# A change to a kernel

A Trainium2 kernel in raw Bass. Each change is traced through the code before it is run; then its result is given, and at the end why.

## The inputs

The reference program's inputs, by name, type and shape:

~~~text
x: float32 [4, 256, 256]
ctx_1024: float32 [4, 256, 128]
g_xattn: float32 [2]
g_ffn: float32 [2]
L0_xattn_Wq: float32 [128, 128]
L0_xattn_bq: float32 [128]
L0_xattn_Wk: float32 [128, 128]
L0_xattn_bk: float32 [128]
L0_ffn_gate_w: float32 [1408, 256]
L0_ffn_down_w: float32 [256, 704]
L0_ffn_gate_norm_w: float32 [256]
L0_ffn_down_norm_w: float32 [704]
L1_xattn_Wq: float32 [256, 2048]
L1_xattn_Wk: float32 [128, 2048]
L1_xattn_Wv: float32 [128, 2048]
L1_xattn_Wo: float32 [2048, 256]
L1_xattn_gq: float32 [128]
L1_xattn_gk: float32 [128]
L1_ffn_gate_w: float32 [64, 256]
L1_ffn_gu_w: float32 [64, 128, 256]
L1_ffn_dp_w: float32 [64, 256, 64]
L1_ffn_sh_gate_w: float32 [64, 256]
L1_ffn_sh_up_w: float32 [64, 256]
L1_ffn_sh_down_w: float32 [256, 64]
L1_ffn_sh_gate1_w: float32 [1, 256]
~~~

## The kernel

This version passes the check below. Parts that the changes do not touch are left out, as marked.

~~~python
from contextlib import ExitStack
import concourse.bass as bass
from concourse import mybir
F32 = mybir.dt.float32
F32R = mybir.dt.float32r
BF16 = mybir.dt.bfloat16
ALU = mybir.AluOpType
ACT = mybir.ActivationFunctionType
AX = mybir.AxisListType
P = 128
BATCH, SEQ, HID, CDIM = 4, 256, 256, 128
TOK = BATCH * SEQ
TILES = TOK // P
KH = HID // P
# ... lines 15 to 22 left out
EPAIRS = EXPERTS // 2
# ... lines 24 to 30 left out
def flamingo_kernel(nc, x_tok, ctx_tok, ctxT, qk0, bias0, gains, gate_wT, down_wT, down_tail,
                    norm_g1, norm_g2, gqk, head_qk, head_vo, router_w, expert_w, shared_w,
                    shared_down, outT, w_rows):
    with ExitStack() as ctx:
# ... lines 35 to 38 left out
        pairs = [ctx.enter_context(nc.psum_tensor(f"bank{2 * i}", [P, 2, 512], F32)) for i in range(4)]
        bank = [pairs[i // 2][:, i % 2, :] for i in range(8)]
# ... lines 41 to 54 left out
        tg = sb("tg", [P, 4])
# ... lines 56 to 110 left out
        l_hvo, l_out = [sem("l_hvo0"), sem("l_hvo1")], sem("l_out")
# ... lines 112 to 198 left out
        inter_hi, inter_lo = sd("inter_hi", [P, 2, 512], F32R), sd("inter_lo", [P, 2, 512], F32R)
        s_hi, s_lo = sd("s_hi", [P, KH, 2, EI], F32R), sd("s_lo", [P, KH, 2, EI], F32R)
        sdn_hi, sdn_lo = sd("sdn_hi", [P, HID], F32R), sd("sdn_lo", [P, HID], F32R)
        xT_end = sd("xT_end", [P, KH, TOK])
        final = sd("final", [P, 2, 2, 512])
# ... lines 204 to 212 left out
        t_G, t_U, t_SU, t_W, t_D, t_F, a_silu, a_Ihi, a_Ehi, v_mul1, v_mul2, v_Ilo, v_Elo, v_out = (sem(n) for n in (
            "t_G", "t_U", "t_SU", "t_W", "t_D", "t_F", "a_silu", "a_Ihi", "a_Ehi", "v_mul1", "v_mul2", "v_Ilo", "v_Elo",
            "v_out"))
        GB, UB = 6, 7
        ACC = [[0, 4], [1, 5]]
# ... lines 218 to 222 left out
        def bank4(i):
            return bank[i][:, :].rearrange("p (a n) -> p a n", a=2)
# ... lines 225 to 230 left out
        e_hi, e_lo = front_hi, front_lo
# ... lines 232 to 234 left out
        def split_mm(pe, out, l_hi, l_lo, r_hi_, r_lo_, start, stop):
            pe.matmul(out, l_hi, r_hi_, start=start, stop=False, skip_group_check=True)
            pe.matmul(out, l_hi, r_lo_, start=False, stop=False, skip_group_check=True)
            return pe.matmul(out, l_lo, r_hi_, start=False, stop=stop, skip_group_check=True)
        @block.sync
        def _(sp):
# ... lines 241 to 303 left out
            sp.wait_ge(t_K, GROUPS)
            for q in range(2):
                spread_rows(q, q, 0)
            sp.wait_ge(t_Y, 2 * (GROUPS - PAIRS + 4))
            load_expert(3, 3)
            for q in range(2, 4):
                spread_rows(q, q, 0)
            def first_half(q, r):
                sp.wait_ge(v_Elo, q - 5)
                load_expert(r, q)
                sp.wait_ge(v_mul2, q - 3)
                spread_rows(r, q, 0)
            for q in range(4, 6):
                sp.wait_ge(g_Elo, q - 3)
                load_expert(q - 4, q)
                sp.wait_ge(v_mul2, q - 3)
                spread_rows(q - 4, q, 0)
            for q in range(6, 24):
                first_half(q, q % 4)
            keep_rows(1)
            def move_x(a, b):
                to = xT_end[32 * (b % 4):32 * (b % 4) + 32, b // 4, :].rearrange("p (t n) -> p t n", t=TILES)
                sp.dma_start(to[:, :, 32 * a:32 * a + 32],
                             x_blocks[32 * a:32 * a + 32, :, 32 * b:32 * b + 32]).then_inc(l_xT, 16)
            for q in range(24, EPAIRS):
                first_half(q, q % 4)
                if q >= EPAIRS - 4:
                    sp.wait_ge(v_xT, 4)
                    move_x(q % 4, 0)
            def second_half(e, r):
                sp.wait_ge(v_Elo, e + (EPAIRS - 5))
                load_expert(r, e)
                sp.wait_ge(v_mul2, e + (EPAIRS - 3 if isinstance(e, int) and e < 4 else EPAIRS - 1))
                spread_rows(r, e, 1)
            for e in range(16):
                second_half(e, e % 4)
                if e < 12:
                    move_x(2 * e % 4, 1 + e // 2)
                    move_x(2 * e % 4 + 1, 1 + e // 2)
                else:
                    move_x(e % 4, 7)
            with sp.Fori(4, EPAIRS // 4 - 1) as i:
                for r in range(4):
                    second_half(i * 4 + r, r)
            for hb in range(2):
                sp.wait_ge(v_out, hb + 1)
                sp.dma_start(outT[hb, :, 0:512], final[:, hb, 0, :]).then_inc(l_out, 16)
            for e in range(EPAIRS - 4, EPAIRS):
                second_half(e, e % 4)
            for hb in range(2):
                sp.wait_ge(v_out, 2 + hb + 1)
                sp.dma_start(outT[hb, :, 512:1024], final[:, hb, 1, :]).then_inc(l_out, 16)
            sp.wait_ge(l_out, 64)
        @block.gpsimd
        def _(pool):
            pool.memset(ident[:, :], 0.0).then_inc(pool_const, 1)
            pool.memset(ones[:, :], 1.0).then_inc(pool_const, 1)
            pool.memset(minus_half[:, :], -0.5).then_inc(pool_const, 1)
            pool.memset(minus_magic[:, :], -MAGIC).then_inc(pool_const, 1)
            pool.wait_ge(pool_const, 4)
            pool.affine_select(out=ident[:, :], in_=ident[:, :], compare_op=ALU.not_equal, fill=1.0, base=0,
                               pattern=[[-1, P]], channel_multiplier=1).then_inc(pool_const, 1)
            def power(asked, k, src, dst, n, done):
                pool.wait_ge(asked, k + 1)
                pool.tensor_tensor(dst, src, minus_half[:, 0:n], ALU.pow).then_inc(done, 1)
            def both_w(p):
                pool.wait_ge(l_hqk[p % 2], (p // 2) * 16 + 16)
                link_g(pool, pool.tensor_scalar(w_hi(p), raw[:, p % 2, :], 1.0, 0.0, ALU.mult, ALU.add))
                pool.tensor_tensor(w_lo(p), raw[:, p % 2, :], f(w_hi(p)), ALU.subtract).then_inc(g_Wlo, 1)
            def low_w(p, piece):
                c = slice(piece * 2 * P, (piece + 1) * 2 * P)
                pool.wait_ge(a_Whi, p)
                pool.tensor_tensor(w_lo(p)[:, c], raw[:, p % 2, c], f(w_hi(p)[:, c]),
                                   ALU.subtract).then_inc(g_Wlo, 1)
            def root_0(b):
                c = slice(2 * b, 2 * b + 2)
                pool.wait_ge(v_pw1, b + 1)
                pool.tensor_scalar(negm[:, c], mv[:, c, 0], -1.0, 0.0, ALU.mult, ALU.add)
                link_g(pool, pool.tensor_scalar(vare[:, c], mv[:, c, 1], 1.0, EPS, ALU.mult, ALU.add))
                pool.tensor_tensor(rstd[:, c], vare[:, c], minus_half[:, 0:2], ALU.pow).then_inc(g_pw1, 1)
            def root_1(b):
                c = slice(2 * b, 2 * b + 2)
                pool.wait_ge(v_pw2, b + 1)
                link_g(pool, pool.tensor_scalar(tinyB[:, 0, c], mv[:, c, 1], 1.0 + EPS, EPS * EPS, ALU.mult, ALU.add))
                pool.tensor_tensor(tinyB[:, 1, c], tinyB[:, 0, c], minus_half[:, 0:2], ALU.pow).then_inc(g_pw2, 1)
            def root_2(b):
                c = slice(2 * b, 2 * b + 2)
                pool.wait_ge(a_h1, 2 * b + 2)
                link_g(pool, pool.tensor_scalar(tinyB[:, 5, c], sumh[:, c], 1.0 / INTER, EPS, ALU.mult, ALU.add))
                pool.tensor_tensor(tinyB[:, 6, c], tinyB[:, 5, c], minus_half[:, 0:2], ALU.pow).then_inc(g_pw3, 1)
            def root_3(b):
                c = slice(2 * b, 2 * b + 2)
                pool.wait_ge(v_pw4, b + 1)
                pool.tensor_scalar(negm[:, c], mv[:, c, 0], -1.0, 0.0, ALU.mult, ALU.add)
                link_g(pool, pool.tensor_scalar(vare[:, c], mv[:, c, 1], 1.0, EPS, ALU.mult, ALU.add))
                pool.tensor_tensor(rstd[:, c], vare[:, c], minus_half[:, 0:2], ALU.pow).then_inc(g_pw4, 1)
            def scale_gain(gain, loaded):
                pool.wait_ge(loaded, 16)
                pool.tensor_scalar(gain[:, :], gain[:, :], GAIN, 0.0, ALU.mult, ALU.add).then_inc(g_gain, 1)
            def scale_back_1(b):
                c = slice(2 * b, 2 * b + 2)
                pool.wait_ge(v_sc1, b + 1)
                if b == 0:
                    pool.wait_ge(v_abs, 1)
                    pool.tensor_scalar(wsk[:, 0:1], wsc[:, 0:1], 1.0 / (127.0 * GAIN), 0.0, ALU.mult, ALU.add)
# ... lines 409 to 411 left out
            def scale_back_2(b):
                c = slice(2 * b, 2 * b + 2)
                pool.wait_ge(v_sc2, b + 1)
                if b == 0:
                    pool.wait_ge(v_abs, 2)
                    pool.wait_ge(a_tg, 1)
                    pool.tensor_scalar(wsk[:, 1:2], wsc[:, 1:2], 1.0 / (127.0 * GAIN), tg[:, 2:3], ALU.mult, ALU.mult)
# ... lines 419 to 421 left out
            def normalise_0(b):
                pool.wait_ge(g_pw1, b + 1)
                for i in range(2 * b, 2 * b + 2):
                    pool.tensor_scalar(u[:, i, :], x[:, i, :], negm[:, i:i + 1], rstd[:, i:i + 1], ALU.add,
                                       ALU.mult).then_inc(g_u0, 1)
            def normalise_1(b):
                pool.wait_ge(g_pw4, b + 1)
                for i in range(2 * b, 2 * b + 2):
                    pool.tensor_scalar(u[:, i, :], x[:, i, :], negm[:, i:i + 1], rstd[:, i:i + 1], ALU.add,
                                       ALU.mult).then_inc(g_u1, 1)
            def round_gate(k):
                pool.wait_ge(v_wsi, 1)
                pool.tensor_scalar(gate_raw[:, k, :], gate_raw[:, k, :], wsi[:, 0:1], MAGIC, ALU.mult,
                                   ALU.add).then_inc(g_gr, 1)
# ... lines 436 to 521 left out
            def shared_gate(half):
                pool.wait_ge(a_wexp, 2 * half + 2)
                wait(pool, t_wk, half)
                link_g(pool, pool.tensor_scalar(shg[:, :], shg[:, :], 0.5, 0.5, ALU.mult, ALU.add))
                link_g(pool, pool.tensor_scalar(shcat[:, :, 0].bitcast(F32R), shg[:, :], 1.0, 0.0, ALU.mult, ALU.add))
                pool.tensor_tensor(shcat[:, :, 1].bitcast(F32R), shg[:, :], shcat[:, :, 0],
                                   ALU.subtract).then_inc(g_sg, 1)
            for g in range(GROUPS):
# ... lines 530 to 566 left out
                if g in (27, 29):
                    pool.wait_ge(a_Ehi, q + 1)
                    pool.tensor_tensor(e_lo[:, q, :], e_raw(q), f(e_hi[:, q, :]),
# ... lines 570 to 582 left out
        def _(pe):
# ... lines 584 to 602 left out
            def query_key(i, h, bk):
                pe.matmul(bank[bk][:, :], wqk0[:, i, :], ctxT_raw[:, h * 512:(h + 1) * 512],
                          start=True, stop=True).then_inc(t_qkA, 1)
            def warm():
                pe.wait_ge(pool_const, 2)
                for _ in range(8):
                    pe.matmul(bank[4][:, 0:P], ones[:, :], ones[:, :], start=True, stop=True)
# ... lines 610 to 635 left out
            def sum_abs(parts, bk):
                pe.wait_ge(a_abs, parts[-1] + 1)
                for c in parts:
                    mm = pe.matmul(bank[bk][:, 0:1], ones[:, :], absum[:, c:c + 1], start=c == parts[0],
                                   stop=c == parts[-1], skip_group_check=True)
                mm.then_inc(t_abs, 1)
            def turn_q1(i, bk):
                pe.wait_ge(v_r1, i + 1)
                for k in range(KH):
                    mm = pe.transpose(bank[bk][:, k * P:(k + 1) * P], w1[:, i, k * P:(k + 1) * P], ident[:, :])
                mm.then_inc(t_q1, 1)
            def half_up(i, c0, done):
                for c in (c0, c0 + 1):
                    for k in range(KH):
                        mm = pe.matmul(bank[c][:, 0:HALF], qT[:, i % 2, k, :],
# ... lines 651 to 661 left out
            def turn_q2(i, bk):
                pe.wait_ge(v_r2, i + 1)
                for k in range(KI):
                    n = P if k < 5 else TAIL
                    to, c = bk + k // 4, k % 4
                    mm = pe.transpose(bank[to][0:n, c * P:(c + 1) * P], w2[:, i, k * P:k * P + n], ident[:, :])
                mm.then_inc(t_q2, 1)
            def down(i, bk2):
                pe.wait_ge(a_q2, i + 1)
                for k in range(KI):
                    n = P if k < 5 else TAIL
                    mm = pe.matmul(bank[bk2][:, HID:2 * HID], hT[0:n, i % 2, k, :], down_t[0:n, k, :],
                                   start=k == 0, stop=k == KI - 1)
                mm.then_inc(t_y2, 1)
            def project(out, lhs_hi, lhs_lo, c, p, w0, k, last):
                return split_mm(pe, out, lhs_hi[:, c:c + P], lhs_lo[:, c:c + P], w_hi(p)[:, w0:w0 + 256],
# ... lines 678 to 716 left out
            def scores(n):
                pe.wait_ge(v_Qlo, n + 1)
                pe.wait_ge(v_Klo, n + 1)
                for h in range(2):
                    wait(pe, a_exp, n * 4 - 2 + 2 * h)
                    for t in range(2):
                        c = slice(t * P, (t + 1) * P)
                        mm = split_mm(pe, bank4(SBK[h])[:, t, :], qh[:, h, n % 2, c], ql[:, h, n % 2, c],
# ... lines 725 to 739 left out
            def values(g):
# ... lines 741 to 745 left out
                for j in range(2):
                    mm = split_mm(pe, bank4(OBK), ctx_hi[:, 2 * b + j, :], ctx_lo[:, 2 * b + j, :],
                                  attT_hi[:, :, j, :], attT_lo[:, :, j, :], j == 0, j == 1)
                mm.then_inc(t_O, 1)
            def output(g, h):
# ... lines 751 to 756 left out
                for t in range(2):
                    c = slice(t * P, (t + 1) * P)
                    mm = split_mm(pe, bank4(YBK)[:, t, :], o_hi[:, h, c], o_lo[:, h, c],
# ... lines 760 to 762 left out
            def keep_busy(bk, times):
                for _ in range(times):
                    pe.matmul(bank[bk][:, :], ones_r[:, :], ctxT_hi[:, 0:512], start=True, stop=True)
# ... lines 766 to 784 left out
            def turn_weights(half, bk):
                pe.wait_ge(g_sg, 2 + half)
                wait(pe, v_wt, 3 * half)
                for i in range(4):
                    mm = pe.transpose(bank[bk][0:EXPERTS + 2, i * P:(i + 1) * P], chosen_all[:, i, :], ident[:, :])
# ... lines 790 to 796 left out
            def gate_mm(par, t, bk, part, done):
                for k in range(KH):
                    c = part * 256 + k * P
                    mm = split_mm(pe, bank[bk][:, :], e_hi[:, par, c:c + P], e_lo[:, par, c:c + P],
# ... lines 801 to 803 left out
            def experts_down(par, slot, t, s, start=False):
                pe.wait_ge(v_Ilo, s + 1)
                for hb in range(2):
                    c = 512 + hb * P
                    mm = split_mm(pe, bank[ACC[hb][t]][:, :], e_hi[:, par, c:c + P], e_lo[:, par, c:c + P],
                                  inter_hi[:, slot, :], inter_lo[:, slot, :], start, False)
# ... lines 810 to 1009 left out
            def shared_up(t, bk):
                for k in range(KH):
                    mm = split_mm(pe, bank[bk][:, :], s_hi[:, k, :, :], s_lo[:, k, :, :],
                                  xnT_hi[:, k, t * 512:(t + 1) * 512], xnT_lo[:, k, t * 512:(t + 1) * 512],
                                  k == 0, k == KH - 1)
                mm.then_inc(t_SU, 1)
            def shared_gain(t):
                pe.matmul(bank[2 + t][:, :], ones_r[EXPERTS:EXPERTS + 2, :],
                          shT[EXPERTS:EXPERTS + 2, t * 512:(t + 1) * 512], start=True,
                          stop=True).then_inc(t_W, 1)
            def shared_down_mm(slot, t, s, start):
                pe.wait_ge(v_Ilo, s + 1)
                for hb in range(2):
                    c = slice(hb * P, (hb + 1) * P)
                    pe.matmul(bank[ACC[hb][t]][:, :], sdn_hi[:, c], inter_hi[:, slot, :], start=start, stop=False,
                              skip_group_check=True)
                    mm = pe.matmul(bank[ACC[hb][t]][:, :], sdn_lo[:, c], inter_hi[:, slot, :], start=False,
                                   stop=t == 0, skip_group_check=True)
                    mm.then_inc(t_F, 1)
            pe.wait_ge(a_wk, 3)
            shared_gain(0)
            shared_gain(1)
            pe.wait_ge(g_rw, 6)
            pe.wait_ge(a_silu, EPAIRS)
            shared_up(0, GB)
            pe.wait_ge(v_mul1, EPAIRS)
            shared_up(1, UB)
            experts_down(3, 1, 0, EPAIRS - 1)
            for e in range(4):
                q, s = EPAIRS + e, EPAIRS + 2 + e
                if e == 0:
                    pe.wait_ge(v_mul1, EPAIRS + 1)
                step(e, e % 2, 1, s, q)
                if e == 0:
                    shared_down_mm(0, 0, EPAIRS, False)
                    pe.wait_ge(v_mul2, EPAIRS + 2)
                    shared_down_mm(1, 1, EPAIRS + 1, True)
                else:
                    experts_down(e - 1, (e - 1) % 2, 1, s - 1)
            with pe.Fori(1, EPAIRS // 4 - 1) as i:
                for r in range(4):
                    s = i * 4 + (EPAIRS + 2 + r)
                    step(r, r % 2, 1, s, i * 4 + (EPAIRS + r))
                    experts_down((r - 1) % 4, (r - 1) % 2, 1, s - 1)
            for r in range(3):
                q = 2 * EPAIRS - 4 + r
                step(r, r % 2, 1, q + 2, q)
                experts_down((r - 1) % 4, (r - 1) % 2, 1, q + 1)
            def last_up(cols, bk, part, done):
                for k in range(KH):
                    c = part * 256 + k * P
# ... lines 1061 to 1075 stand in the diff
            pe.wait_ge(v_mul1, 2 * EPAIRS + 1)
            last_up(slice(512, 768), UB, 1, t_U)
# ... lines 1078 to 1085 stand in the diff
                act.wait_ge(t_u, k + 1)
                act.activation(xnT_hi[:, :, j * 256:(j + 1) * 256], bank4(bk), ACT.Copy).then_inc(a_u, 1)
            def copy_rows_0(b, bk):
                act.wait_ge(t_u0, b + 1)
                act.activation(xT[:, :, b * 256:(b + 1) * 256], bank4(bk), ACT.Copy).then_inc(a_x0, 1)
            def copy_qk(i, h, k, bk):
                act.wait_ge(t_qkA, k + 1)
                if k == 0:
                    act.wait_ge(l_bias, 16)
                act.activation(qkA[:, i, h * 512:(h + 1) * 512], bank[bk][:, :], ACT.Identity,
                               bias=bqk[:, i:i + 1]).then_inc(a_qkA, 1)
            def exp_A(b, bk):
                act.wait_ge(v_mA, b + 1)
                for m in range(2):
                    act.activation(attA[:, b, m, :], bank4(bk)[:, m, :], ACT.Exp, bias=nmA[:, b, m:m + 1],
                                   accum_out=sumA[:, b, m:m + 1]).then_inc(a_eA, 1)
            def copy_att(b, bk):
                act.wait_ge(t_aA, b + 1)
                wait(act, t_oA, b - 1)
                act.activation(attT_A[:, b % 2, :, :], bank4(bk), ACT.Copy).then_inc(a_aA, 1)
            def split_w(p):
                act.wait_ge(l_hqk[p % 2], (p // 2) * 16 + 16)
                act.activation(w_hi(p), raw[:, p % 2, :], ACT.Copy).then_inc(a_Whi, 1)
            def square_k(n, bk):
                act.wait_ge(a_rawK, n + 1)
                for c in range(4):
                    sq = bank[bk][:, c * D:(c + 1) * D]
                    act.activation(sq, sq, ACT.Square,
                                   accum_out=ssq[:, n % 2, 4 + c:5 + c]).then_inc(a_sqK, 1)
            def copy_q1(i, bk):
                act.wait_ge(t_q1, i + 1)
                wait(act, t_z1, i - 1)
                act.activation(qT[:, i % 2, :, :].rearrange("p k n -> p (k n)"), bank[bk][:, 0:HID], ACT.Identity,
                               bias=minus_magic[:, 0:1]).then_inc(a_q1, 1)
            def turn_gate(k):
                act.wait_ge(g_gr, k + 1)
                act.activation(gate_t[:, k, :], gate_raw[:, k, :], ACT.Sign, bias=minus_magic[:, 0:1]).then_inc(a_gw, 1)
            def silu_0(i):
                act.wait_ge(t_y1, i + 1)
                if i == 0:
                    act.wait_ge(a_abs, 3)
                act.wait_ge(g_sc1, i // 2 + 1)
                wait(act, v_h1, i - 1)
                act.activation(silu_g[:, i % 2, :].rearrange("p (c n) -> p c n", c=2), pairs[0][:, :, 0:HALF],
                               ACT.Silu, scale=tinyB[:, 4, i:i + 1]).then_inc(a_s1, 1)
            def square_h(i):
                act.wait_ge(v_h1, i + 1)
# ... lines 1133 to 1140 left out
            def raw_q(n, bk=QBK):
                act.wait_ge(t_Q, n + 1)
                wait(act, t_TQ, n - 1)
                act.activation(q_raw[:, n % 2, :, :, :].rearrange("p t h d -> p (t h d)"), bank[bk][:, :],
                               ACT.Copy).then_inc(a_rawQ, 1)
            def square_q(n, bk=QBK):
                act.wait_ge(a_rawQ, n + 1)
                wait(act, v_mq, n - 1)
                for c in range(4):
                    sq = bank[bk][:, c * D:(c + 1) * D]
                    act.activation(sq, sq, ACT.Square,
                                   accum_out=ssq[:, n % 2, c:c + 1]).then_inc(a_sqQ, 1)
            def raw_k(n, bk=KBK):
                act.wait_ge(t_K, n + 1)
                wait(act, t_TK, n - 1)
                act.activation(k_raw[:, n % 2, :, :, :].rearrange("p t h d -> p (t h d)"), bank[bk][:, :],
# ... lines 1157 to 1179 left out
            def high_m(p, bk=KBK):
# ... lines 1181 to 1185 left out
                act.activation(m_hi[:, p, :, :], bank4(bk), ACT.Copy, scale=tg[:, 1:2]).then_inc(a_Mhi, 1)
# ... lines 1187 to 1190 left out
            def keep_rows(half, bk):
                act.wait_ge(t_wk, half + 1)
                act.activation(w_keep[0:EXPERTS + 2, half, :], bank[bk][0:EXPERTS + 2, :], ACT.Copy).then_inc(a_wk, 1)
# ... lines 1194 to 1197 left out
            def split_e(q):
                act.wait_ge(l_exp[q % 4], (q // 4) * 16 + 16)
                act.activation(e_hi[:, q % 4, :], e_raw(q % 4), ACT.Copy).then_inc(a_Ehi, 1)
            def silu(slot, s, q):
                act.wait_ge(t_G, q + 1)
                wait(act, v_mul1, s - 1)
                act.activation(gate_s[:, slot, :], bank[GB][:, :], ACT.Silu).then_inc(a_silu, 1)
            def high_inter(slot, s):
                act.wait_ge(v_mul2, s + 1)
                act.activation(inter_hi[:, slot, :], inter[:, slot, :], ACT.Copy).then_inc(a_Ihi, 1)
            def silu_shared(slot, s, t, bk):
                act.wait_ge(t_SU, t + 1)
                act.wait_ge(v_mul1, s - 1)
                act.activation(gate_s[EI:P, slot, :], bank[bk][0:EI, :], ACT.Silu).then_inc(a_silu, 1)
            def high_shared(slot, s):
                act.wait_ge(v_mul2, s + 1)
                act.activation(inter_hi[EI:P, slot, :], inter[EI:P, slot, :], ACT.Copy).then_inc(a_Ihi, 1)
# ... lines 1215 to 1217 left out
            def gates():
                act.wait_ge(l_small, 16)
                act.activation(tg[:, :], gains_raw[:, :], ACT.Tanh).then_inc(a_tg, 1)
# ... lines 1221 to 1238 left out
            def load_table(function):
                act.activation(spare[:, :], tg[:, 0:1], function)
# ... lines 1241 to 1393 left out
            def step(r, slot, s, q, expert_turn):
# ... lines 1395 to 1398 left out
                act.activation(e_hi[:, (r + 2) % 4, :], e_raw((r + 2) % 4), ACT.Copy).then_inc(a_Ehi, 1)
# ... lines 1400 to 1403 left out
            for q in range(2, 24):
                if q == 17:
                    silu(1, q, q)
                    weight_exps(1)
                    act.activation(spare[:, :], tg[:, 0:1], ACT.Silu)
# ... lines 1409 to 1411 left out
                else:
                    step(q, q % 2, q, q, (q + 2) // 4)
                if q in (8, 11):
                    copy_rows(6 + q // 11, 2 + q // 11, TBK[q // 11])
                if q == 20:
                    keep_rows(1, 3)
                if q == 21:
                    keep_shared()
            with act.Fori(6, EPAIRS // 4) as i:
                for r in range(4):
                    step(r, r % 2, i * 4 + r, i * 4 + r, i + (r + 2) // 4)
            silu_shared(0, EPAIRS, 0, GB)
            silu_shared(1, EPAIRS + 1, 1, UB)
            act.wait_ge(t_D, EPAIRS - 1)
            high_shared(0, EPAIRS)
            act.wait_ge(t_D, EPAIRS)
            high_shared(1, EPAIRS + 1)
            for e in range(4):
                q, s = EPAIRS + e, EPAIRS + 2 + e
                silu(e % 2, s, q)
                if e < 2:
                    act.wait_ge(t_F, 2 * e + 2)
                else:
                    act.wait_ge(t_D, q - 1)
                high_inter(e % 2, s)
                split_e(q + 2)
            with act.Fori(1, EPAIRS // 4 - 1) as i:
                for r in range(4):
                    q = i * 4 + (EPAIRS + r)
                    step(r, r % 2, i * 4 + (EPAIRS + 2 + r), q, i + (EPAIRS + r + 2) // 4)
            for r in range(3):
                q = 2 * EPAIRS - 4 + r
                if r < 2:
                    step(r, r % 2, q + 2, q, (q + 2) // 4)
                else:
                    last_steps(r % 2, q + 2, q)
            def last_silu(half, bk, s):
                cols = slice(half * 256, (half + 1) * 256)
                act.wait_ge(t_G, 2 * EPAIRS + half)
                act.wait_ge(v_mul1, 2 * EPAIRS)
                act.activation(gate_s[:, 1, cols], bank[bk][:, 0:256], ACT.Silu).then_inc(a_silu, 1)
            def last_high(half, s):
                cols = slice(half * 256, (half + 1) * 256)
                act.wait_ge(v_mul2, s + 1)
                act.activation(inter_hi[:, 1, cols], inter[:, 1, cols], ACT.Copy).then_inc(a_Ihi, 1)
            last_silu(0, GB, 2 * EPAIRS + 1)
            last_silu(1, 2, 2 * EPAIRS + 2)
            act.wait_ge(t_D, 2 * EPAIRS - 2)
            last_high(0, 2 * EPAIRS + 1)
            last_high(1, 2 * EPAIRS + 2)
        @block.vector
        def _(dve):
            T = tinyB
            def tile_stats(i0, i1):
                for i in range(i0, i1):
                    ins = dve.bn_stats(stats[:, i, :], x[:, i, :])
                link(dve, ins)
                for i in range(i0, i1):
                    ins = dve.bn_aggr(mv[:, i, :], stats[:, i, :])
                return ins
            def ask_rstd(i0, i1, asked):
                dve.tensor_scalar(vare[:, i0:i1], mv[:, i0:i1, 1], EPS, None, ALU.add).then_inc(asked, 1)
            def normalise(i0, i1):
                for i in range(i0, i1):
                    dve.tensor_scalar(u[:, i, :], x[:, i, :], mv[:, i, 0:1], rstd[:, i:i + 1], ALU.subtract,
                                      ALU.mult).then_inc(v_u, 1)
            def low_rows(k, j, bk):
                dve.wait_ge(a_u, k + 1)
                c = slice(j * 256, (j + 1) * 256)
                dve.tensor_tensor(xnT_lo[:, :, c], bank4(bk), f(xnT_hi[:, :, c]),
                                  ALU.subtract).then_inc(c_u, 1)
            def stats_0(b):
                dve.wait_ge(l_x[b // 2], 16)
                tile_stats(2 * b, 2 * b + 2).then_inc(v_pw1, 1)
            def max_A(b, bk):
                dve.wait_ge(t_eA, b + 1)
                dve.tensor_reduce(nmA[:, b, :], bank4(bk), AX.X, ALU.max, negate=True).then_inc(v_mA, 1)
            def norm_A(b):
                dve.wait_ge(a_eA, 2 * b + 2)
                link(dve, dve.reciprocal(invA[:, b, :], sumA[:, b, :]))
                for m in range(2):
                    ins = dve.tensor_scalar(attA[:, b, m, :], attA[:, b, m, :], invA[:, b, m:m + 1], None,
                                            ALU.mult)
                ins.then_inc(v_nA, 1)
            def add_A(b, bk):
                dve.wait_ge(t_oA, b + 1)
                if b == 0:
                    dve.wait_ge(a_tg, 1)
                xb = x[:, 2 * b:2 * b + 2, :]
                dve.scalar_tensor_tensor(xb, bank4(bk), tg[:, 0:1], xb, ALU.mult, ALU.add).then_inc(v_xA, 1)
            def stats_1(b):
                dve.wait_ge(v_xA, b + 1)
                tile_stats(2 * b, 2 * b + 2).then_inc(v_pw2, 1)
                dve.wait_ge(v_pw2, b + 1)
            def times_g1(b):
                if b == 0:
                    dve.wait_ge(g_gain, 1)
                for i in range(2 * b, 2 * b + 2):
                    ins = dve.scalar_tensor_tensor(w1[:, i, :], x[:, i, :], mv[:, i, 0:1], g1[:, :], ALU.subtract,
                                                   ALU.mult)
                link(dve, ins)
            def absmax_1(b):
                c = slice(2 * b, 2 * b + 2)
                link(dve, dve.tensor_reduce(T[:, 3, c], w1[:, c, :], AX.X, ALU.max, apply_absolute_value=True))
                link(dve, dve.reciprocal(T[:, 10, c], T[:, 3, c]))
            def scales_1(b):
                c = slice(2 * b, 2 * b + 2)
# ... lines 1519 to 1522 left out
            def round_1(i):
                dve.tensor_scalar(w1[:, i, :], w1[:, i, :], T[:, 2, i:i + 1], MAGIC, ALU.mult,
                                  ALU.add).then_inc(v_r1, 1)
            def weight_scale(i, bk, n):
                dve.wait_ge(t_abs, i + 1)
                dve.tensor_scalar(wsc[:, i:i + 1], bank[bk][:, 0:1], 1.0 / n, EPS, ALU.mult,
# ... lines 1529 to 1532 left out
            def round_down():
                dve.tensor_scalar(down_raw[:, :, :], down_raw[:, :, :], wsi[:, 1:2], MAGIC, ALU.mult,
                                  ALU.add).then_inc(v_dr, 1)
# ... lines 1536 to 1551 left out
            def scales_2(b):
                c = slice(2 * b, 2 * b + 2)
# ... lines 1554 to 1559 left out
            def round_2(i):
                dve.tensor_scalar(w2[:, i, :], w2[:, i, :], sc2[:, i:i + 1], MAGIC, ALU.mult,
                                  ALU.add).then_inc(v_r2, 1)
            def add_down(i, bk2):
                dve.wait_ge(t_y2, i + 1)
                dve.wait_ge(g_sc2, i // 2 + 1)
                dve.scalar_tensor_tensor(x[:, i, :], bank[bk2][:, HID:2 * HID], T[:, 7, i:i + 1], x[:, i, :],
                                         ALU.mult, ALU.add).then_inc(v_xB, 1)
# ... lines 1568 to 1572 left out
            def first_mean_k(n):
                dve.wait_ge(a_sqK, n * 4 + 4)
                wait(dve, g_rk, n)
                dve.tensor_scalar(msq[:, 4:8], ssq[:, n % 2, 4:8], 1.0 / D, EPS, ALU.mult, ALU.add).then_inc(v_mk, 1)
# ... lines 1577 to 1584 left out
            def mean_k(n):
# ... lines 1586 to 1588 left out
                for c in range(4):
                    k = k_raw[:, n % 2, c // 2, c % 2, :]
                    dve.tensor_tensor_reduce(out=k_sq[:, c // 2, c % 2, :], in0=k, in1=k, scale=1.0, scalar=0.0,
                                             op0=ALU.mult, op1=ALU.add,
# ... lines 1593 to 1595 left out
                dve.tensor_scalar(msq[:, 4:8], ssq[:, n % 2, 4:8], 1.0 / D, EPS, ALU.mult, ALU.add).then_inc(v_mk, 1)
            def mean_q(n):
                dve.wait_ge(a_sqQ, n * 4 + 4)
                wait(dve, g_rq, n)
                dve.tensor_scalar(msq[:, 0:4], ssq[:, n % 2, 0:4], 1.0 / D, EPS, ALU.mult, ALU.add).then_inc(v_mq, 1)
# ... lines 1601 to 1617 left out
            def add_output(b):
                dve.wait_ge(t_Y, 16 * b + 16)
                xb = x[:, 2 * b:2 * b + 2, :]
                dve.tensor_tensor(xb, bank4(YBK), xb, ALU.add).then_inc(v_Y, 1)
# ... lines 1622 to 1624 left out
            def low_m(p, bk=KBK):
                dve.wait_ge(a_Mhi, p + 1)
                dve.scalar_tensor_tensor(m_lo[:, p, :, :], bank4(bk), tg[:, 1:2], f(m_hi[:, p, :, :]), ALU.mult,
                                         ALU.subtract).then_inc(v_Mlo, 1)
            def take_logits(half, j, bk):
# ... lines 1630 to 1633 left out
                dve.tensor_tensor(logits[:, 2 * j:2 * j + 2, :], bank4(bk)[:, :, LOGC:2 * LOGC],
                                  logits[:, 2 * j:2 * j + 2, :], ALU.add).then_inc(v_log, 1)
# ... lines 1636 to 1651 left out
            def sum_weights(half):
                dve.wait_ge(a_wexp, 2 * half + 2)
                link(dve, dve.tensor_tensor(chosen[:, :, :], chosen[:, :, :], wexp[:, :, :], ALU.mult))
                link(dve, dve.tensor_reduce(wsum[:, :], chosen[:, :, :], AX.X, ALU.add))
# ... lines 1656 to 1660 left out
            def low_e(q):
                dve.wait_ge(a_Ehi, q + 1)
                dve.tensor_tensor(e_lo[:, q % 4, :], e_raw(q % 4), f(e_hi[:, q % 4, :]),
                                  ALU.subtract).then_inc(v_Elo, 1)
            def times_up(slot, s, q):
                dve.wait_ge(a_silu, s + 1)
                dve.wait_ge(t_U, q + 1)
                dve.tensor_tensor(prod[:, slot, :], gate_s[:, slot, :], bank[UB][:, :],
                                  ALU.mult).then_inc(v_mul1, 1)
            def shared_times_up(slot, s, bk):
                dve.wait_ge(a_silu, s + 1)
                dve.tensor_tensor(prod[EI:P, slot, :], gate_s[EI:P, slot, :], bank[bk][EI:P, :],
                                  ALU.mult).then_inc(v_mul1, 1)
            def times_shared(slot, s, t):
# ... lines 1675 to 1677 left out
                dve.tensor_tensor(inter[EI:P, slot, :], prod[EI:P, slot, :], bank[2 + t][EI:P, :],
                                  ALU.mult).then_inc(v_mul2, 1)
            def low_shared(slot, s):
                dve.wait_ge(a_Ihi, s + 1)
                dve.tensor_tensor(inter_hi[0:EI, slot, :], inter[EI:P, slot, :], f(inter_hi[EI:P, slot, :]),
                                  ALU.subtract).then_inc(v_Ilo, 1)
# ... lines 1684 to 1688 left out
            def low_inter(slot, s):
                dve.wait_ge(a_Ihi, s + 1)
                dve.tensor_tensor(inter_lo[:, slot, :], inter[:, slot, :], f(inter_hi[:, slot, :]),
                                  ALU.subtract).then_inc(v_Ilo, 1)
# ... lines 1693 to 1843 left out
                    mean_k(n - 1)
                    mean_q(n - 1)
                if g + 2 < GROUPS and g != 28:
                    low_k(g + 2)
                if g + 1 < GROUPS:
                    for h in range(2):
                        row_inverse(g + 1, h)
                if g % PAIRS == 0 and g:
                    add_output(g // PAIRS - 1)
                if g in (10, 17):
                    dve.wait_ge(v_Y, 1 + g // 17)
                    link(dve, tile_stats(g // 17 * 2, g // 17 * 2 + 2))
                    ask_rstd(g // 17 * 2, g // 17 * 2 + 2, v_pw5)
                if g in (12, 18):
                    dve.wait_ge(g_pw5, 1 + g // 18)
                    normalise(g // 18 * 2, g // 18 * 2 + 2)
                if g == 22:
                    best_eight(0)
                    shift_logits()
                if g == 23:
                    choose()
                if g == 25:
                    sum_weights(0)
                if g == GROUPS - 2:
                    low_e(2)
            times_up(0, 0, 0)
            low_o(GROUPS - 1)
            times_loaded(0, 0, 0, 0)
            low_inter(0, 0)
            low_e(3)
            times_up(1, 1, 1)
            times_loaded(1, 1, 1, 0)
            add_output(3)
            dve.wait_ge(v_Y, 4)
            low_inter(1, 1)
            def products(r, slot, s, q, turn):
                times_up(slot, s, q)
                times_loaded(slot, s, r % 4, turn)
            def low_parts(r, slot, s, expert):
                low_inter(slot, s)
                dve.wait_ge(a_Ehi, expert + 1)
                dve.tensor_tensor(e_lo[:, (r + 2) % 4, :], e_raw((r + 2) % 4), f(e_hi[:, (r + 2) % 4, :]),
                                  ALU.subtract).then_inc(v_Elo, 1)
            def step(r, slot, s, q, expert, turn):
                products(r, slot, s, q, turn)
                low_parts(r, slot, s, expert)
            def last_steps(r, slot, s, q, turn):
                times_up(slot, s, q)
                times_loaded(slot, s, r % 4, turn)
                low_inter(slot, s)
            def finish(t):
                for hb in range(2):
                    dve.wait_ge(t_F, 4 * t + hb + 1)
                    dve.scalar_tensor_tensor(final[:, hb, t, :], bank[ACC[hb][t]][:, :], tg[:, 3:4],
                                             xT_end[:, hb, t * 512:(t + 1) * 512], ALU.mult, ALU.add).then_inc(v_out, 1)
            for q in range(2, 24):
                products(q, q % 2, q, q, q // 4)
                if q in (2, 3, 4, 5):
                    link(dve, tile_stats(q + 2, q + 3))
                if q == 5:
                    ask_rstd(4, TILES, v_pw5)
                if q == 6:
                    dve.wait_ge(g_pw5, 3)
                if q in (6, 7, 9, 10):
                    normalise(q - 2 - q // 9, q - 1 - q // 9)
                if q == 14:
                    best_eight(1)
                if q == 15:
                    shift_logits()
                if q == 16:
                    choose()
                if q == 18:
                    sum_weights(1)
                if q == 19:
                    weights()
                if q in (20, 21, 22, 23):
                    t = slice(2 * (q - 20), 2 * (q - 20) + 2)
                    dve.transpose(x_blocks[:, t, :], x[:, t, :]).then_inc(v_xT, 1)
                low_parts(q, q % 2, q, q + 2)
                if q in (8, 11):
                    low_rows(6 + q // 11, 2 + q // 11, TBK[q // 11])
                if q in (12, 13):
                    take_logits(1, q - 12, q - 10)
            with dve.Fori(6, EPAIRS // 4) as i:
                for r in range(4):
                    step(r, r % 2, i * 4 + r, i * 4 + r, i * 4 + (r + 2), i)
            shared_times_up(0, EPAIRS, GB)
            times_shared(0, EPAIRS, 0)
            shared_times_up(1, EPAIRS + 1, UB)
            low_shared(0, EPAIRS)
            times_shared(1, EPAIRS + 1, 1)
            low_shared(1, EPAIRS + 1)
            for e in range(4):
                q, s = EPAIRS + e, EPAIRS + 2 + e
                step(e, e % 2, s, q, q + 2, q // 4)
            with dve.Fori(1, 5) as i:
                for r in range(4):
                    step(r, r % 2, i * 4 + (EPAIRS + 2 + r), i * 4 + (EPAIRS + r), i * 4 + (EPAIRS + r + 2),
                         i + EPAIRS // 4)
            dve.wait_ge(l_xT, 32 * 16)
            finish(0)
            with dve.Fori(5, EPAIRS // 4 - 1) as i:
                for r in range(4):
                    step(r, r % 2, i * 4 + (EPAIRS + 2 + r), i * 4 + (EPAIRS + r), i * 4 + (EPAIRS + r + 2),
                         i + EPAIRS // 4)
            for r in range(3):
                q = 2 * EPAIRS - 4 + r
                if r < 2:
                    step(r, r % 2, q + 2, q, q + 2, q // 4)
                else:
                    last_steps(r, r % 2, q + 2, q, q // 4)
            def last_loaded(half, s):
                cols = slice(half * 256, (half + 1) * 256)
                dve.wait_ge(a_silu, s + 1)
                dve.wait_ge(l_wall[3], EPAIRS // 2 * 32)
                dve.tensor_tensor(prod[:, 1, cols], gate_s[:, 1, cols], w_all[:, 3, cols], ALU.mult).then_inc(v_mul1, 1)
            def last_up(half, bk, s):
                cols = slice(half * 256, (half + 1) * 256)
                dve.wait_ge(v_mul1, s + 1)
                dve.wait_ge(t_U, 2 * EPAIRS + half)
                dve.wait_ge(a_Ihi, 2 * EPAIRS)
                dve.tensor_tensor(inter[:, 1, cols], prod[:, 1, cols], bank[bk][:, 0:256], ALU.mult).then_inc(v_mul2, 1)
            def last_low(half, s):
                cols = slice(half * 256, (half + 1) * 256)
                dve.wait_ge(a_Ihi, s + 1)
                dve.tensor_tensor(inter_lo[:, 1, cols], inter[:, 1, cols], f(inter_hi[:, 1, cols]),
                                  ALU.subtract).then_inc(v_Ilo, 1)
            last_loaded(0, 2 * EPAIRS + 1)
            last_up(0, UB, 2 * EPAIRS + 1)
            last_loaded(1, 2 * EPAIRS + 2)
            last_up(1, 3, 2 * EPAIRS + 2)
            last_low(0, 2 * EPAIRS + 1)
            last_low(1, 2 * EPAIRS + 2)
            finish(1)
def kernel(**inputs):
    import numpy as np
    import concourse.bacc as bacc
    from concourse.bass_utils import run_bass_kernel_spmd
    a = {k: np.asarray(v) for k, v in inputs.items()}
    def tiles(v):
        return v.reshape(TILES, P, v.shape[-1]).transpose(1, 0, 2)
    def parts(v):
        return v.reshape(-1, P, v.shape[-1]).transpose(1, 0, 2)
    ctx2 = a["ctx_1024"].reshape(TOK, CDIM)
    wq = a["L1_xattn_Wq"].reshape(KH, P, PAIRS, 2, D).transpose(2, 1, 0, 3, 4).reshape(PAIRS, P, 512)
    wk = a["L1_xattn_Wk"].reshape(P, PAIRS, 2 * D).transpose(1, 0, 2)
    wv = a["L1_xattn_Wv"].reshape(CDIM, PAIRS, 2, D).transpose(1, 3, 2, 0).reshape(PAIRS, D, 2 * CDIM)
    wo = a["L1_xattn_Wo"].reshape(PAIRS, 2, D, HID).transpose(0, 2, 1, 3).reshape(PAIRS, D, 2 * HID)
    gu = a["L1_ffn_gu_w"].reshape(EPAIRS, 2, 2, EI, KH, P).transpose(0, 5, 2, 4, 1, 3).reshape(EPAIRS, P, 512)
    dp = a["L1_ffn_dp_w"].reshape(EPAIRS, 2, HID, EI).transpose(0, 1, 3, 2).reshape(EPAIRS, P, HID)
    router = np.concatenate([a["L1_ffn_gate_w"], a["L1_ffn_sh_gate1_w"],
                             np.zeros((1, HID), np.float32)], 0).T
    downT = a["L0_ffn_down_w"].T
    arrays = {
        "x_tok": tiles(a["x"].reshape(TOK, HID)),
        "ctx_tok": tiles(ctx2),
        "ctxT": ctx2.T,
        "qk0": np.stack([a["L0_xattn_Wq"].T, a["L0_xattn_Wk"].T], 1),
        "bias0": np.stack([a["L0_xattn_bq"], a["L0_xattn_bk"]], 1),
        "gains": np.broadcast_to(np.concatenate([a["g_xattn"], a["g_ffn"]])[None, :], (P, 4)),
        "gate_wT": parts(a["L0_ffn_gate_w"].T),
        "down_wT": parts(downT[:5 * P]),
        "down_tail": downT[5 * P:],
        "norm_g1": a["L0_ffn_gate_norm_w"],
        "norm_g2": a["L0_ffn_down_norm_w"],
        "gqk": np.stack([a["L1_xattn_gq"], a["L1_xattn_gk"]], 1),
        "head_qk": np.concatenate([wq, wk], 2),
        "head_vo": np.concatenate([wv, wo], 2),
        "router_w": parts(router),
        "expert_w": np.concatenate([gu, dp], 2),
        "shared_w": np.stack([parts(a["L1_ffn_sh_gate_w"].T), parts(a["L1_ffn_sh_up_w"].T)], 1),
        "shared_down": a["L1_ffn_sh_down_w"].T,
    }
    arrays = {k: np.ascontiguousarray(v) for k, v in arrays.items()}
    nc = bacc.Bacc("TRN2", target_bir_lowering=False, num_devices=1)
    aps = [nc.dram_tensor(f"in_{k}", v.shape, mybir.dt.from_np(v.dtype), kind="ExternalInput").ap()
           for k, v in arrays.items()]
    out = nc.dram_tensor("outT", (KH, P, TOK), F32, kind="ExternalOutput").ap()
    w_rows = nc.dram_tensor("w_rows", (EXPERTS, TOK), F32, kind="Internal").ap()
    flamingo_kernel(nc, *aps, out, w_rows)
    r = run_bass_kernel_spmd(nc, [{f"in_{k}": v for k, v in arrays.items()}], core_ids=[0])
    outT = r.results[0]["outT"]
    return np.ascontiguousarray(outT.reshape(HID, TOK).T).reshape(BATCH, SEQ, HID)
~~~

## The check

Each version is built for the chip and then run in the instruction-level simulator with its race detector on. The run must end, and the outputs must be finite and agree with the reference within bounds. A version can fail by a data race, a semaphore race, a deadlock, NaN or inf, wrong values, a read of memory that it has not written, or a refusal by the build. The simulator fills memory that was never written with NaN and refuses most reads of bytes that still belong to an earlier tile.

## Change 1, to the kernel above

~~~diff
--- before.py
+++ after.py
@@ -1061,15 +1061,14 @@
                     mm = split_mm(pe, bank[bk][:, 0:256], e_hi[:, 3, c:c + P], e_lo[:, 3, c:c + P],
                                   xnT_hi[:, k, cols], xnT_lo[:, k, cols], k == 0, k == KH - 1)
                 mm.then_inc(done, 1)
-            def last_down(half, s):
-                pe.wait_ge(v_Ilo, s + 1)
-                cols = slice(half * 256, (half + 1) * 256)
-                for hb in range(2):
-                    c = 512 + hb * P
+            def last_down(hb):
+                c = 512 + hb * P
+                for half in range(2):
+                    cols = slice(half * 256, (half + 1) * 256)
+                    pe.wait_ge(v_Ilo, 2 * EPAIRS + 2 + half)
                     mm = split_mm(pe, bank[ACC[hb][1]][:, cols], e_hi[:, 3, c:c + P], e_lo[:, 3, c:c + P],
                                   inter_hi[:, 1, cols], inter_lo[:, 1, cols], False, half == 1)
-                    if half:
-                        mm.then_inc(t_F, 1)
+                mm.then_inc(t_F, 1)
             pe.wait_ge(v_Elo, 2 * EPAIRS - 2)
             pe.wait_ge(a_silu, 2 * EPAIRS + 1)
             last_up(slice(512, 768), GB, 0, t_G)
@@ -1078,8 +1077,8 @@
             last_up(slice(768, 1024), 2, 0, t_G)
             last_up(slice(768, 1024), 3, 1, t_U)
             experts_down(2, 0, 1, 2 * EPAIRS)
-            last_down(0, 2 * EPAIRS + 1)
-            last_down(1, 2 * EPAIRS + 2)
+            last_down(0)
+            last_down(1)
         @block.scalar
         def _(act):
             def copy_rows(k, j, bk):
~~~

### Trace

1. The diff, in order.
 - Hunk 1 redefines `last_down`. The argument `half` becomes `hb`, the argument `s` goes, and the loop over `hb` with one half per call becomes a loop over `half` with one `hb` per call. It touches banks `ACC[0][1]` = 4 and `ACC[1][1]` = 5, column slices 0:256 and 256:512, `e_hi`/`e_lo` slot 3, `inter_hi`/`inter_lo` slot 1, and semaphores `v_Ilo` and `t_F`.
 - In the same hunk the wait moves inside the half loop as `pe.wait_ge(v_Ilo, 2 * EPAIRS + 2 + half)`, and `mm.then_inc(t_F, 1)` moves after that loop.
 - Hunk 2 changes the calls to `last_down(0)` and `last_down(1)`, with no s argument.

2. Issue order. Before: (half 0, hb 0), (half 0, hb 1), (half 1, hb 0, inc), (half 1, hb 1, inc). After: (hb 0, half 0), (hb 0, half 1, inc), (hb 1, half 0), (hb 1, half 1, inc). Write E for EPAIRS. The old waits were s + 1 with s = 2E+1 and 2E+2, that is 2E+2 for half 0 and 2E+3 for half 1. The new ones are 2E+2+0 and 2E+2+1. The thresholds per half are identical.

3. Do the values of `v_Ilo` mean what those thresholds assume? The DVE increments it in this order: the E low parts of the first phase, two `low_shared` (total E+2), then second-phase `low_inter` calls. Those are four, then (5-1)*4 = 16, then the Fori from 5 to E/4-1, then three more: E-1 in all. The total is 2E+1. `last_low(0, ...)` makes 2E+2 and `last_low(1, ...)` makes 2E+3. So 2E+2 says `inter_lo[:, 1, 0:256]` is written and 2E+3 says columns 256:512 are. The preceding `experts_down(2, 0, 1, 2 * EPAIRS)` waits for 2E+1, which agrees.

4. Who writes `inter_hi[:, 1, cols]`? ACT `last_high(half, s)` does, with an increment of `a_Ihi`. `last_low` waits `a_Ihi` for s+1 = 2E+2 or 2E+3 before its own increment of `v_Ilo`, so the PE wait covers the high part through that chain. Both operands of half 0 and half 1 are therefore ordered before the PE read, in either hb.

5. In the second call the PE waits for 2E+2 when it has already observed 2E+3. Could that be met by a wrong increment? All increments come from the DVE in its own order, nothing clears the semaphore at this point in the printed lines, and the PE's earlier wait for 2E+3 already implies it. The wait is redundant and unambiguous.

6. The weights: `e_hi[:, 3, c:c + P]` with c = 512 or 640. `pe.wait_ge(v_Elo, 2 * EPAIRS - 2)` stands ahead of the four `last_up` calls and is untouched. Slot 3 is not reloaded afterwards, since `second_half` ends at e = E-1. Reading the down columns in the new order meets the same bytes.

7. `t_F` counts. `shared_down_mm` runs twice with two increments each: 4. New `last_down(0)` makes 5 after its half 1, and `last_down(1)` makes 6. `finish(1)` waits `4 * t + hb + 1` = 5 for hb 0 and 6 for hb 1. Value 5 must mean that bank 4 is complete: by then the PE has issued both halves of bank 4. The Trainium skill's TensorE page states that matmuls start and complete in program order, and the increment rides on the last matmul of half 1, so half 0 is complete too. `mm` after the loop is bound to half == 1, the third product of `split_mm`.

8. Does the earlier release of hb 0 create a PSUM bank conflict? At `t_F` = 5 the DVE may read bank 4 while the PE still writes bank 5, now with two halves (six matmuls) outstanding instead of one half. Under the skill's PSUM page a collision needs the same bank and quadrant; `finish(1)` with hb 0 touches `bank[ACC[0][1]]` = 4 only, and `last_down(1)` touches 5 only. The read of bank 5 waits for 6, which follows the last write there. No overlap arises.

9. Accumulation. All matmuls pass `start` False, so no has_written bits are cleared in banks 4 and 5 by the change. The opening was `shared_down_mm(1, 1, EPAIRS + 1, True)`, with a True start for each hb over the full 512 columns. Columns 0:256 are added onto once per hb, as are 256:512. The stop flag is `half == 1`, the same as before on each region; the skill says it has no observable effect on the chip, and `split_mm` passes `skip_group_check=True`. For each bank element the sequence of additions is unchanged, so the sums are the same bit for bit.

10. Can a cycle appear? The first call now blocks on 2E+3 before any bank 5 work. That increment needs `last_low(1)`, which needs `a_Ihi` = 2E+3, hence `last_high(1)` and `v_mul2` = 2E+3. DVE `last_up(1, 3, ...)` needs `t_U` = 2E+1 and the silu needs `t_G` = 2E+1. Both come from PE `last_up` calls issued before `last_down`. ACT also needs `t_D` at 2E-2. With s_prev = 2E the `experts_down(2, ...)` increments stand ahead of `last_down`, and the old `last_down` never touched `t_D` either. The DVE reaches `finish(1)` only after both `last_low`, so no wait there holds back the increments that `last_down` waits for.

11. Remaining consumers: `act.wait_ge(t_F, 2 * e + 2)` uses 2 and 4, both from the shared down matmuls, and `finish(0)` uses 1 and 2. The sync engine waits `v_out` at 3 and 4, still incremented by `finish(1)` in hb order. Shapes: output [P, 256], stationary [P, 128], moving [P, 256], the same as before. The Python argument counts match the new signature.

12. Weighing. The diff reorders three-matmul groups across two independent banks while keeping both thresholds and both `t_F` meanings. The riskiest new access is the DVE read of bank 4 at `t_F` = 5 beside a longer run of PE writes; it is closed by `ACC = [[0, 4], [1, 5]]` and by the increment sitting on the half 1 matmul of that hb. The forecast is that the version passes.

Verdict before the run: it passes the check (chance of passing: 97 in 100).

### Result

The version passed the check. It also gave the right result on a Trainium2 chip.

## Why change 1 passed

A near version failed with a data race:

~~~text
PsumBankConflict: PSUM bank conflict (core 0): DVE READ(bank4) and the earlier PE WRITE(bank4) both use PSUM bank 4, partitions 0-31, and nothing orders them: the earlier instruction is PE instruction #3579 and engine DVE is only synchronized with PE instructions through #3576.
Prior Instruction I-5293 :  PE Matmult out=[dt.float32@bank4_set+256:[[1024, 128], [1, 256]]] in=[dt.float32r@inter_hi_set+768:[[1024, 128], [1, 256]], dt.float32r@front_lo_set+2816:[[3840, 128], [1, 128]]] start_tensor_calc=False stop_tensor_calc=True tile_size=(128, 128) tile_position=(0, 0)  update:S[t_F]++1
[cut]
~~~

From that version to this one (the hunks that bear on the fault; 3 others are left out):

~~~diff
--- before.py
+++ after.py
@@ -1062,9 +1062,12 @@
                                   xnT_hi[:, k, cols], xnT_lo[:, k, cols], k == 0, k == KH - 1)
                 mm.then_inc(done, 1)
-            def last_down(hb, half):
-                cols = slice(half * 256, (half + 1) * 256)
+            def last_down(hb):
                 c = 512 + hb * P
-                split_mm(pe, bank[ACC[hb][1]][:, cols], e_hi[:, 3, c:c + P], e_lo[:, 3, c:c + P],
-                         inter_hi[:, 1, cols], inter_lo[:, 1, cols], False, half == 1).then_inc(t_F, 1)
+                for half in range(2):
+                    cols = slice(half * 256, (half + 1) * 256)
+                    pe.wait_ge(v_Ilo, 2 * EPAIRS + 2 + half)
+                    mm = split_mm(pe, bank[ACC[hb][1]][:, cols], e_hi[:, 3, c:c + P], e_lo[:, 3, c:c + P],
+                                  inter_hi[:, 1, cols], inter_lo[:, 1, cols], False, half == 1)
+                mm.then_inc(t_F, 1)
             pe.wait_ge(v_Elo, 2 * EPAIRS - 2)
             pe.wait_ge(a_silu, 2 * EPAIRS + 1)
@@ -1075,10 +1078,6 @@
             last_up(slice(768, 1024), 3, 1, t_U)
             experts_down(2, 0, 1, 2 * EPAIRS)
-            pe.wait_ge(v_Ilo, 2 * EPAIRS + 2)
-            last_down(0, 0)
-            pe.wait_ge(v_Ilo, 2 * EPAIRS + 3)
-            last_down(0, 1)
-            last_down(1, 0)
-            last_down(1, 1)
+            last_down(0)
+            last_down(1)
         @block.scalar
         def _(act):
@@ -1895,15 +1891,9 @@
                 times_loaded(slot, s, r % 4, turn)
                 low_inter(slot, s)
-            def finish_first():
+            def finish(t):
                 for hb in range(2):
-                    dve.wait_ge(t_F, hb + 1)
-                    dve.scalar_tensor_tensor(final[:, hb, 0, :], bank[ACC[hb][0]][:, :], tg[:, 3:4],
-                                             xT_end[:, hb, 0:512], ALU.mult, ALU.add).then_inc(v_out, 1)
-            def finish_quarter(hb, half):
-                c = slice(half * 256, (half + 1) * 256)
-                dve.wait_ge(t_F, 4 + 2 * hb + half + 1)
-                dve.scalar_tensor_tensor(final[:, hb, 1, c], bank[ACC[hb][1]][:, c], tg[:, 3:4],
-                                         xT_end[:, hb, 512 + half * 256:768 + half * 256], ALU.mult,
-                                         ALU.add).then_inc(v_out, 1)
+                    dve.wait_ge(t_F, 4 * t + hb + 1)
+                    dve.scalar_tensor_tensor(final[:, hb, t, :], bank[ACC[hb][t]][:, :], tg[:, 3:4],
+                                             xT_end[:, hb, t * 512:(t + 1) * 512], ALU.mult, ALU.add).then_inc(v_out, 1)
             for q in range(2, 24):
                 products(q, q % 2, q, q, q // 4)
@@ -1984,7 +1974,5 @@
             last_low(0, 2 * EPAIRS + 1)
             last_low(1, 2 * EPAIRS + 2)
-            for hb in range(2):
-                for half in range(2):
-                    finish_quarter(hb, half)
+            finish(1)
 def kernel(**inputs):
     import numpy as np
~~~

The weakest place is the DVE's read of bank 4 while the PE still works on the last expert. `finish(1)` waits with `dve.wait_ge(t_F, 4 * t + hb + 1)`, so for 5 and then 6. In the new `last_down(hb)` the line `mm.then_inc(t_F, 1)` stands after the `half` loop. Value 5 therefore comes only after both column halves of bank 4, and the six matmuls still to come go to bank 5. The TensorE page states that matmuls complete in program order. Each half still waits for its operands: `2 * EPAIRS + 2 + half` gives the old thresholds.

The near version incremented `t_F` once per `(hb, half)`, and `finish_quarter(0, 0)` read columns 0:256 of bank 4 at value 5. The message names a PE write at `bank4_set+256`, #3579, with the DVE synchronized only through #3576. That is three matmuls earlier, one `split_mm`: the end of `last_down(0, 0)` against the end of `last_down(0, 1)`. The columns are disjoint, but the bank and partitions are the same. The message states the rule, and the PSUM page agrees: guard by bank and quadrant, not by address. The DVE instruction is not printed, so `finish_quarter(0, 0)` is likely rather than named.

The trace in hindsight. The forecast was right. Steps 7 and 8 decided it: `t_F` = 5 rides on the half 1 matmul of hb 0, and `ACC` puts the remaining writes in bank 5. Step 3's recount holds: E + 2, then 4 + 16 + (E - 24) + 3 = E - 1, in total 2E + 1. Step 10 leaned on left-out lines for the `t_D` increments inside `experts_down`; the completed run settles that no deadlock occurs. Step 5 could see no clear of `v_Ilo` only in the printed lines; the pass shows no semaphore race was reported. The chip result settles the values there.

To carry over. When a change reorders matmul groups or moves their increment, check that each count a PSUM reader waits for follows every write to that whole bank and quadrant that does not itself wait for the read, not just the writes to the columns it reads.
